# A change to a kernel

A Trainium2 kernel in raw Bass. Each change is traced through the code before it is run; then its result is given, and at the end why.

## The inputs

From the reference program:

~~~python
kernel_name = 'mk_seq_preln_d1_jaxref_r8_34f60e'
_drawn_inputs = setup_inputs
def setup_inputs(seed: int=0):
    np.random.seed(seed)
    _w = jnp.asarray
    def _L0_attn_setup():
        import jax, jax.numpy as jnp
        import numpy as np
        EPS = 1e-05
        NUM_HEADS = 16
        FEATURE_DIM = 16
        CHUNK = 64
        def _phi(x):
            f = x.shape[-1]
            return (x[..., :, None] * x[..., None, :]).reshape(*x.shape[:-1], f * f)
        key = jax.random.key(seed)
        ks = jax.random.split(key, 5)
        b, l, d = (4, 256, 128)
        h, f = (NUM_HEADS, FEATURE_DIM)
        hd = d // h
        scale = 0.02
        return {'hidden_states': jax.random.normal(ks[0], (b, l, d), jnp.float32), 'Wq': jax.random.normal(ks[1], (d, h * f), jnp.float32) * scale, 'Wk': jax.random.normal(ks[2], (d, h * f), jnp.float32) * scale, 'Wv': jax.random.normal(ks[3], (d, h * hd), jnp.float32) * scale, 'Wo': jax.random.normal(ks[4], (h * hd, d), jnp.float32) * scale}
    _L0_attn_in = _L0_attn_setup()
    def _L0_ffn_setup():
        import jax, jax.numpy as jnp
        import numpy as np
        B, S, D, E, K = (4, 256, 128, 8, 2)
        H = 4 * D
        key = jax.random.key(seed)
        ks = jax.random.split(key, 4)
        sc = lambda n: 1.0 / np.sqrt(n)
        return {'x': jax.random.normal(ks[0], (B, S, D), jnp.float32), 'gate_w': jax.random.normal(ks[1], (D, E), jnp.float32) * sc(D), 'gate_b': jnp.zeros((E,), jnp.float32), 'w1': jax.random.normal(ks[2], (E, D, H), jnp.float32) * sc(D), 'b1': jnp.zeros((E, H), jnp.float32), 'w2': jax.random.normal(ks[3], (E, H, D), jnp.float32) * sc(H), 'b2': jnp.zeros((E, D), jnp.float32)}
    _L0_ffn_in = _L0_ffn_setup()
    _d = {'L0_attn_hidden_states': _L0_attn_in['hidden_states'], 'L0_attn_Wq': _L0_attn_in['Wq'], 'L0_attn_Wk': _L0_attn_in['Wk'], 'L0_attn_Wv': _L0_attn_in['Wv'], 'L0_attn_Wo': _L0_attn_in['Wo'], 'L0_ffn_gate_w': _L0_ffn_in['gate_w'], 'L0_ffn_gate_b': _L0_ffn_in['gate_b'], 'L0_ffn_w1': _L0_ffn_in['w1'], 'L0_ffn_b1': _L0_ffn_in['b1'], 'L0_ffn_w2': _L0_ffn_in['w2'], 'L0_ffn_b2': _L0_ffn_in['b2']}
    _x0 = _d['L0_attn_hidden_states']
    _d['L0_attn_hidden_states'] = jax.random.normal(jax.random.fold_in(jax.random.key(seed), 1), (16, 256, 128), dtype=_x0.dtype)
    del _x0
    return _d
def setup_inputs(seed=0):
    import zlib
    import numpy as np
    out = dict(_drawn_inputs(seed))
    spreads = {'L0_ffn_gate_b': (0.0, 0.1), 'L0_ffn_b1': (0.0, 0.1), 'L0_ffn_b2': (0.0, 0.1)}
    factors = {}
    for name, (base, spread) in spreads.items():
        noise = np.random.default_rng([zlib.crc32(name.encode()), seed]).standard_normal(out[name].shape)
        drawn = base * np.exp(spread * noise) if base else spread * noise
        out[name] = jnp.asarray(drawn.astype(out[name].dtype))
    for name, factor in factors.items():
        out[name] = (out[name] * factor).astype(out[name].dtype)
    return out
~~~

## The kernel

This version passes the check below. Parts that the changes do not touch are left out, as marked.

~~~python
import math
import numpy as np
import concourse.bass as bass
from concourse import mybir
from contextlib import ExitStack
def after(engine, semaphore, count):
    if not (isinstance(count, int) and count <= 0):
        engine.wait_ge(semaphore, count)
def attention_moe_kernel(nc, x, Wq, Wk, Wv, Wo, gate_w, gate_b, w1, b1, w2, b2, out):
    fp32 = mybir.dt.float32
    bf16 = mybir.dt.bfloat16
    i32 = mybir.dt.int32
    ALU = mybir.AluOpType
    ACT = mybir.ActivationFunctionType
    AX = mybir.AxisListType
    NB, L, D = x.shape
    P = 128
    NTK = L // P
    H, F, HD = 16, 16, 8
    E, _, FF = w1.shape
    FC = FF // P
    TOK = NB * L
    LN_EPS = 1e-5
    ATT_EPS = 1e-5
    TINY = 1e-30
    Q_SCALE = float(F) ** -0.5
    HG = P // F
    NG = H // HG
    GROUPS = 4
    GH = H // GROUPS
    STRIP = 32
    SUB = 16
    SW = L + P
    PAIR = 2
    NP = NB // PAIR
    PT = PAIR * NTK
    DE = D + E
    ROWW = D + 3
    MEAN, FACTOR, IDCOL = D, D + 1, D + 2
    SHIFT = MEAN
    REGION = TOK + P
    PADDED = 3
    NOWHERE = TOK
    TILES = TOK // P + E - 1
    EARLY = NP - 2
    WAVE = EARLY * PT - (E - 1)
    LENGTH = (WAVE, TILES - WAVE)
    PACK, BITS = 8, 3
    WORDS = -(-max(LENGTH) // PACK)
    WIDE = WORDS * PACK
    XR, W1, Y, XWT = 20, 6, 10, 4
    region = nc.dram_tensor("expert_rows", (E * REGION + P, ROWW), fp32, kind="Internal").ap()
    ctx = ExitStack()
    with ctx:
        def sb(name, shape, dt=fp32):
            return ctx.enter_context(nc.sbuf_tensor(name, shape, dt))
        def sem(name):
            return ctx.enter_context(nc.semaphore(name))
        wq_sb = sb("wq_sb", [P, H * F])
        wk_sb = sb("wk_sb", [P, H * F])
        wv_sb = sb("wv_sb", [P, DE])
        wo_sb = sb("wo_sb", [P, DE])
        woT = sb("woT", [P, D])
        gw_sb = sb("gw_sb", [P, E])
        gb_sb = sb("gb_sb", [P, E])
        w1_t = [sb(f"w1_t{i}", [P, FF]) for i in range(W1)]
        w2_sb = sb("w2_sb", [P, E * FC * D])
        b1_rows = sb("b1_rows", [E * FC, P])
        b1_sb = sb("b1_sb", [P, E * FC])
        b2_sb = sb("b2_sb", [P, E * D])
        ident = sb("ident", [P, P])
        centre = sb("centre", [P, P])
        before = sb("before", [P, P], bf16)
        ones = sb("ones", [P, P], bf16)
        minus_half = sb("minus_half", [P, PAIR, NTK])
# ... lines 76 to 129 left out
        below = sb("below", [1, E, E])
        passed = sb("passed", [1, WIDE, E])
        row_i = [sb(f"row_i{w}", [1, WIDE], i32) for w in range(2)]
        expert_i = [sb(f"expert_i{w}", [1, WORDS], i32) for w in range(2)]
        upto_w = sb("upto_w", [1, E + 1])
        less = sb("less", [1, E])
        step_b = sb("step_b", [1, E])
        tile_row_b = sb("tile_row_b", [1, WIDE])
        xr = [sb(f"xr{i}", [P, ROWW]) for i in range(XR)]
        xw = [sb(f"xw{i}", [P, D]) for i in range(2)]
        xwT = [sb(f"xwT{i}", [P, P]) for i in range(XWT)]
        hT = [sb(f"hT{i}", [P, FF]) for i in range(2)]
        y_sb = [sb(f"y_sb{i}", [P, D]) for i in range(Y)]
        sc = ctx.enter_context(nc.psum_tensor("sc", [P, GH, 512], fp32))
        av, p5, p6, p7 = [ctx.enter_context(nc.psum_tensor(n, [P, 512], fp32)) for n in ("av", "p5", "p6", "p7")]
        projected = p7[:, 0:NTK * DE].rearrange("p (j d) -> p j d", j=NTK)
        counted = p7[:, NTK * DE:NTK * DE + (PT + 1) * E]
        up_bank = [[sc[:, 0, :], sc[:, 1, :]], [sc[:, 2, :], sc[:, 3, :]]]
        xw_bank = p6[:, :]
        down_bank = [av[:, :], p5[:, :]]
        wk_in = sem("wk_in")
        attn_w = sem("attn_w")
        gate_in = sem("gate_in")
        bias_in = sem("bias_in")
        moe_w = sem("moe_w")
        pads_in = sem("pads_in")
        pool_const = sem("pool_const")
# ... lines 157 to 196 left out
        counts_read = sem("counts_read")
        place_step = sem("place_step")
        slots_ready = sem("slots_ready")
        rows_out = [sem(f"rows_out{w}") for w in range(2)]
        table_step = sem("table_step")
        left_ready = sem("left_ready")
        table_ready = [sem(f"table_ready{w}") for w in range(2)]
        xr_in = [sem(f"xr_in{i}") for i in range(XR)]
        xw_ready = sem("xw_ready")
        xwt_done = sem("xwt_done")
        xwT_ready = sem("xwT_ready")
        up_done = sem("up_done")
        hT_low = sem("hT_low")
        hT_high = sem("hT_high")
        w1_in = [sem(f"w1_in{i}") for i in range(W1)]
        b1_done = sem("b1_done")
        b1_ready = sem("b1_ready")
        down_done = sem("down_done")
        y_begun = sem("y_begun")
        y_ready = sem("y_ready")
        y_out = [sem(f"y_out{i}") for i in range(Y)]
        ATTN_WEIGHTS = 3 * 16
        MOE_WEIGHTS = 3 * 16
        PADS = (REGION // (PADDED * P) + 1) * 16
        CORE, LATE, TAIL, LOGITS, CHOICE, SEND = 1, 2, 3, 4, 5, 6
        PERIODS = range(-1, NB + CORE)
        def of(p, lag):
            return p - lag if 0 <= p - lag < NB else None
        def pair_of(p, lag):
            return (p - lag) // PAIR if 0 <= p - lag < NB and (p - lag) % PAIR == 0 else None
        def ln1_count(b):
            return b + 1 if b < PAIR else b // PAIR + PAIR
        def of_pair(t, k):
            return t[:, PAIR * k:PAIR * k + PAIR]
        def flat(ap):
            return ap.rearrange("p b j -> p (b j)")
        def loaded(engine, table, most):
            return nc.values_load_multi_w_load_instructions(
                table, engines=[engine.engine], min_val=0, max_val=most,
                skip_runtime_bounds_check_because="the table's entries are clamped to that range")[1]
        def experts(engine, w):
            engine.wait_ge(table_ready[w], 1)
            words = loaded(engine, expert_i[w][0:1, :], E ** PACK - 1)
            return [(words[t // PACK] >> (BITS * (t % PACK))) & (E - 1) for t in range(LENGTH[w])]
        def written(engine, t):
            if t >= 0:
                engine.wait_ge(y_out[t % Y], 16 * (t // Y + 1))
        block = ctx.enter_context(nc.Block(no_gpsimd_drain=True))
        @block.sync
        def _(sp):
            def load_x(b):
                sp.dma_start(rows[:, b, :, 0:D], x[b].rearrange("(j p) d -> p j d", p=P)).then_inc(x_in[b], 16)
            load_x(0)
            sp.dma_start(wk_sb[:, :], Wk).then_inc(wk_in, 16)
            load_x(1)
            sp.dma_start(wq_sb[:, :], Wq).then_inc(attn_w, 16)
            sp.dma_start(gw_sb[:, :], gate_w).then_inc(gate_in, 16)
            sp.dma_start(wo_sb[:, 0:D], Wo).then_inc(attn_w, 16)
            sp.dma_start(wv_sb[:, 0:D], Wv).then_inc(attn_w, 16)
            for b in range(2, 6):
                load_x(b)
            sp.dma_start(gb_sb[:, :], gate_b.partition_broadcast(P)).then_inc(bias_in, 16)
            for b in range(6, NB):
                load_x(b)
            sp.dma_start(w2_sb[:, :].rearrange("p (e c n) -> p e c n", e=E, c=FC),
                         w2.rearrange("e (c f) n -> f e c n", c=FC)).then_inc(moe_w, 16)
            sp.dma_start(b1_rows[:, :], b1.rearrange("e (c f) -> (e c) f", f=P)).then_inc(moe_w, 16)
            sp.dma_start(b2_sb[:, :], b2.rearrange("e n -> (e n)").partition_broadcast(P)).then_inc(moe_w, 16)
            sp.wait_ge(pool_const, 1)
            regions = region[0:E * REGION, :].rearrange("(e r) w -> e r w", e=E)
            for lo in range(0, REGION, PADDED * P):
                sp.dma_start(regions[:, lo:lo + PADDED * P, :].rearrange("e (p k) w -> p e (k w)", p=P),
                             pad_rows[:, :, :].rearrange("p k w -> p (k w)").unsqueeze(1)
                             .broadcast_to([P, E, PADDED * ROWW])).then_inc(pads_in, 16)
            sp.dma_start(region[E * REGION:E * REGION + P, :], pad_rows[:, 0, :]).then_inc(pads_in, 16)
            def load_w1(t, e):
                after(sp, up_done, t - W1 + 1)
                sp.dma_start(w1_t[t % W1][:, :], w1[bass.ds(e, 1)].rearrange("e d n -> d (e n)")
                             ).then_inc(w1_in[t % W1], 16)
            def load_rows(t, row):
                written(sp, t - XR)
                sp.dma_start(xr[t % XR][:, :], region[bass.ds(row, P), :]).then_inc(xr_in[t % XR], 16)
            e = experts(sp, 0)
            row = loaded(sp, row_i[0][0:1, 0:WAVE], E * REGION)
            for t in range(4):
                load_w1(t, e[t])
            sp.wait_ge(rows_out[0], 16 * EARLY * PT)
            for t in range(WAVE):
                load_rows(t, row[t])
                if t in (3, 5):
                    load_w1((t + 5) // 2, e[(t + 5) // 2])
            for t in range(W1, WAVE):
                load_w1(t, e[t])
            e = e + experts(sp, 1)
            LEAD, SOME = 4, 4
            def places(t):
                t -= WAVE
                return loaded(sp, row_i[1][0:1, t:min(t + SOME, TILES - WAVE)], E * REGION)
            row = row + places(WAVE)
            sp.wait_ge(rows_out[1], 16 * (NP - EARLY) * PT)
            for t in range(WAVE, TILES):
                for n in range(WAVE if t == WAVE else t + LEAD - 1, min(t + LEAD, TILES)):
                    if n == len(row):
                        row = row + places(n)
                    load_rows(n, row[n])
                    if n == WAVE:
                        load_w1(t, e[t])
                if t > WAVE:
                    load_w1(t, e[t])
            for t in range(TILES - Y, TILES):
                written(sp, t)
        @block.scalar
        def _(act):
            def copy_gate():
                act.wait_ge(gate_step, 1)
                nc.scalar.copy(wv_sb[:, D:DE], av[:, 0:E]).then_inc(gate_made, 1)
                act.wait_ge(gate_step, 2)
                nc.scalar.copy(woT[:, :], p7[:, 0:D]).then_inc(gate_made, 1)
            def copy_gated_output():
                act.wait_ge(gate_step, 3)
                nc.scalar.copy(wo_sb[:, D:DE], av[:, 0:E]).then_inc(gate_made, 1)
            def square(b, g):
                act.wait_ge(scored, GROUPS * b + g + 1)
                after(act, av_done, GROUPS * (b - 1) + g + 1)
                nc.scalar.activation(scores[g][:, :, :, :].rearrange("p c a t -> p c (a t)"), sc[:, :, 0:SW],
                                     ACT.Square, scale=Q_SCALE).then_inc(squared, 1)
            def exponent(k):
                act.wait_ge(shifted_ready, k + 1)
                after(act, onehot_ready, k)
                nc.scalar.activation(expo[:, :, :], shifted[:, :, :], ACT.Exp).then_inc(expo_ready, 1)
            def copy_xnT(b):
                act.wait_ge(tn_done, b + 1)
                after(act, v_done, b - 1)
                nc.scalar.copy(xnT[b % 2][:, :], p6[:, 0:L]).then_inc(xnT_ready, 1)
            def copy_q(b):
                act.wait_ge(q_done, b + 1)
                after(act, scored, GROUPS * (b - 1))
                nc.scalar.copy(q_sb[b % 2][:, :], p6[:, :]).then_inc(q_ready, 1)
            def copy_u(b):
                act.wait_ge(av_done, GROUPS * (b + 1))
                after(act, tu_done, b)
                nc.scalar.copy(u_sb[:, :], av[:, :]).then_inc(u_ready, 1)
            def copy_oT(b):
                act.wait_ge(to_done, b + 1)
                after(act, wo_done, b)
                nc.scalar.copy(oT[:, :], p7[:, 0:L]).then_inc(oT_ready, 1)
            copy_xnT(0)
            copy_q(0)
# ... lines 345 to 361 left out
                    square(core, 2)
                if nxt is not None and nxt > 0:
                    copy_xnT(nxt)
                if core is not None:
                    square(core, 3)
                if p == NB:
                    exponent(NP - 2)
                if late is not None:
                    copy_oT(late)
            def copy_xwT(t):
                act.wait_ge(xwt_done, t + 1)
                after(act, up_done, t - XWT + 1)
                nc.scalar.copy(xwT[t % XWT][:, :], xw_bank[:, 0:P]).then_inc(xwT_ready, 1)
            def normalise(t):
                act.wait_ge(xr_in[t % XR], 16 * (t // XR + 1))
                after(act, xwt_done, t - 1)
                nc.scalar.activation(xw[t % 2][:, :], xr[t % XR][:, 0:D], ACT.Identity, bias=xr[t % XR][:, MEAN:MEAN + 1],
                                     scale=xr[t % XR][:, FACTOR:FACTOR + 1]).then_inc(xw_ready, 1)
            def relu_low(t, e):
                act.wait_ge(up_done, t + 1)
                after(act, down_done, t - 1)
                for c in range(FC // 2):
                    ins = nc.scalar.activation(hT[t % 2][:, c * P:(c + 1) * P], up_bank[t % 2][0][:, c * P:(c + 1) * P],
                                               ACT.Relu, bias=b1_sb[:, bass.ds(e * FC + c, 1)])
                ins.then_inc(hT_low, 1)
            act.wait_ge(b1_done, 1)
            nc.scalar.copy(b1_sb[:, :], xw_bank[:, 0:E * FC]).then_inc(b1_ready, 1)
            e = experts(act, 0)
            normalise(0)
            normalise(1)
            copy_xwT(0)
            copy_xwT(1)
            copy_u(NB - 1)
            normalise(2)
            act.wait_ge(b1_ready, 1)
            for t in range(TILES):
                relu_low(t, e[t])
                if t + 2 < TILES:
                    copy_xwT(t + 2)
                if t + 3 < TILES:
                    normalise(t + 3)
                if t == 1:
                    copy_oT(NB - 1)
                if t == 5:
                    exponent(NP - 1)
                if t == WAVE - 3:
                    e = e + experts(act, 1)
        @block.gpsimd
        def _(pool):
            nc.gpsimd.memset(ident[:, :], 0.0)
            nc.gpsimd.memset(before[:, :], 1.0)
            nc.gpsimd.memset(ones[:, :], 1.0)
            nc.gpsimd.memset(minus_half[:, :, :], -0.5)
            nc.gpsimd.memset(ties[:, :, :], -TINY)
            nc.gpsimd.memset(base[:, :], -float(REGION))
            nc.gpsimd.iota(parity_i[:, :], pattern=[[0, 1]], base=0, channel_multiplier=1).then_inc(pool_step, 1)
            pool.wait_ge(pool_step, 1)
            nc.gpsimd.affine_select(out=ident[:, :], in_=ident[:, :], compare_op=ALU.not_equal, fill=1.0,
                                    base=0, pattern=[[-1, P]], channel_multiplier=1).then_inc(pool_step, 1)
            nc.gpsimd.affine_select(out=before[:, :], in_=before[:, :], compare_op=ALU.is_gt, fill=0.0,
                                    base=0, pattern=[[1, P]], channel_multiplier=-1)
            nc.gpsimd.affine_select(out=ties[:, :, :], in_=ties[:, :, :], compare_op=ALU.is_gt, fill=TINY,
                                    base=0, pattern=[[1, E], [-1, E]], channel_multiplier=0)
            nc.gpsimd.iota(number1_i[:, :], pattern=[[1, E]], base=1, channel_multiplier=0)
            nc.gpsimd.iota(tile_i[:, :], pattern=[[1, WIDE]], base=0, channel_multiplier=0).then_inc(pool_step, 1)
            pool.wait_ge(pool_step, 3)
            nc.gpsimd.tensor_copy(number1[:, :], number1_i[:, :])
            nc.gpsimd.tensor_copy(tile_no[:, :], tile_i[:, :])
            def mask(b, g):
                pool.wait_ge(squared, GROUPS * b + g + 1)
                nc.gpsimd.affine_select(out=scores[g][:, :, 0:2, :], in_=scores[g][:, :, 0:2, :],
                                        compare_op=ALU.is_ge, fill=0.0, base=0,
                                        pattern=[[0, GH], [0, 2], [1, P]], channel_multiplier=-1).then_inc(masked, 1)
            def norm1_root(n, at):
                pool.wait_ge(ln1_stats, n)
                nc.gpsimd.tensor_scalar_add(ve1[:, at, :], mv1[:, at, :, 1], LN_EPS).then_inc(ln1_var, 1)
                pool.wait_ge(ln1_var, n)
                nc.gpsimd.tensor_tensor(rstd1[:, at, :], ve1[:, at, :], minus_half[:, 0:at.stop - at.start, :],
                                        ALU.pow).then_inc(ln1_rstd, 1)
            def norm2_root(k):
                pool.wait_ge(ln2_stats, PAIR * k + PAIR)
                nc.gpsimd.tensor_scalar_add(of_pair(ve2, k), of_pair(rows, k)[:, :, :, FACTOR],
                                            LN_EPS).then_inc(ln2_var, 1)
                pool.wait_ge(ln2_var, k + 1)
                nc.gpsimd.tensor_tensor(of_pair(rstd2, k), of_pair(ve2, k), minus_half[:, :, :],
                                        ALU.pow).then_inc(ln2_rstd, 1)
            def scatter(b):
                pool.wait_ge(slots_ready, b // PAIR + 1)
                if b == 0:
                    pool.wait_ge(pads_in, PADS)
                for j in range(NTK):
                    nc.gpsimd.indirect_dma_start(
                        out=region, out_offset=bass.IndirectOffsetOnAxis(ap=slot_i[:, b, j:j + 1], axis=0),
                        in_=rows[:, b, j, :], in_offset=None).then_inc(rows_out[b // (PAIR * EARLY)], 16)
            nc.gpsimd.memset(pad_rows[:, :, :], 0.0)
            nc.gpsimd.iota(rows[:, :, :, IDCOL].bitcast(i32), pattern=[[L, NB], [P, NTK]], base=0,
                           channel_multiplier=1).then_inc(pool_step, 1)
            pool.wait_ge(pool_step, 4)
            nc.gpsimd.memset(pad_rows[:, :, IDCOL].bitcast(i32), NOWHERE).then_inc(pool_const, 1)
            for b in range(PAIR):
                norm1_root(b + 1, slice(b, b + 1))
            def send_result(t):
                pool.wait_ge(y_ready, t + 1)
                nc.gpsimd.indirect_dma_start(
                    out=out.rearrange("b l d -> (b l) d"),
                    out_offset=bass.IndirectOffsetOnAxis(ap=xr[t % XR][:, IDCOL:IDCOL + 1].bitcast(i32), axis=0),
                    in_=y_sb[t % Y][:, :], in_offset=None,
                    bounds_check=TOK - 1, oob_is_err=False).then_inc(y_out[t % Y], 16)
            for p in PERIODS:
                core, send, roots1, logits = of(p, CORE), of(p, SEND), pair_of(p, -3), pair_of(p, LOGITS)
                if p == NB:
# ... lines 473 to 480 left out
                    mask(core, 1)
                if logits is not None and p < NB:
                    norm2_root(logits)
                if core is not None:
                    mask(core, 2)
                if send is not None and p < NB:
                    scatter(send)
                if core is not None:
                    mask(core, 3)
            scatter(NB - 4)
            norm2_root(NP - 1)
            scatter(NB - 3)
            for t in range(TILES):
                if t == 8:
                    scatter(NB - 2)
                    scatter(NB - 1)
                send_result(t)
        @block.vector
        def _(dve):
            def norm1_stats(batches, n):
                for b in batches:
                    dve.wait_ge(x_in[b], 16)
                    for j in range(NTK):
                        ins = nc.vector.bn_stats(stats1[:, b, j, :], rows[:, b, j, 0:D])
                ins.then_inc(ln1_step, 1)
                dve.wait_ge(ln1_step, n)
                for b in batches:
                    for j in range(NTK):
                        ins = nc.vector.bn_aggr(mv1[:, b, j, :], stats1[:, b, j, :])
                ins.then_inc(ln1_stats, 1)
            def norm1_apply(b):
                dve.wait_ge(ln1_rstd, ln1_count(b))
                after(dve, tn_done, b - 1)
                for j in range(NTK):
                    ins = nc.vector.tensor_scalar(xn[b % 2][:, j, :], rows[:, b, j, 0:D], mv1[:, b, j, 0:1],
                                                  rstd1[:, b, j:j + 1], ALU.subtract, ALU.mult)
                ins.then_inc(xn_ready, 1)
                nc.vector.tensor_tensor(std1[:, b, :], ve1[:, b, :], rstd1[:, b, :], ALU.mult)
# ... lines 519 to 543 left out
            def part_k(b):
                dve.wait_ge(k_done, b + 1)
                after(dve, scored, GROUPS * (b - 1))
                for r in range(2):
                    ins = nc.vector.tensor_scalar(k_sb[b % 2][r][:, :], p5[:, :], parity[:, r:r + 1], None, ALU.mult)
                ins.then_inc(k_ready, 1)
            def place_v(b):
# ... lines 551 to 556 left out
                nc.vector.tensor_tensor(raw_x[:, b, :, :], projected[:, :, D:DE],
                                        std1[:, b, :].unsqueeze(2).broadcast_to([P, NTK, E]),
                                        ALU.mult).then_inc(v_ready, 1)
            def divide(b):
                dve.wait_ge(tu_done, b + 1)
# ... lines 562 to 567 left out
                nc.vector.tensor_tensor(o_sb[:, :, :, :].rearrange("p j g (h d) -> p (j g) h d", d=HD),
                                        heads[:, :, :, 0:HD],
                                        rden[:, :, :].unsqueeze(3).broadcast_to([P, NG * NTK, HG, HD]),
                                        ALU.mult).then_inc(o_ready, 1)
            def residual(b):
                dve.wait_ge(wo_done, b + 1)
                nc.vector.tensor_tensor(rows[:, b, :, 0:D], projected[:, :, 0:D], rows[:, b, :, 0:D], ALU.add)
                dve.wait_ge(v_ready, b + 1)
                nc.vector.tensor_tensor(raw[:, b, :, :], projected[:, :, D:DE], raw_x[:, b, :, :],
                                        ALU.add).then_inc(x2_ready, 1)
            def norm2_stats(b):
                dve.wait_ge(x2_ready, b + 1)
                for j in range(NTK):
                    ins = nc.vector.bn_stats(stats2[:, b, j, :], rows[:, b, j, 0:D])
                ins.then_inc(ln2_step, 1)
                dve.wait_ge(ln2_step, b + 1)
                for j in range(NTK):
                    ins = nc.vector.bn_aggr(rows[:, b, j, MEAN:FACTOR + 1], stats2[:, b, j, :])
                ins.then_inc(ln2_stats, 1)
            def wide(ap):
                return ap.unsqueeze(2).broadcast_to([P, PT, E])
            def shared(ap):
                return ap.unsqueeze(1).broadcast_to([P, PT, E])
            def logits_then(k, n, ins):
                ins.then_inc(logit_step, 1)
                dve.wait_ge(logit_step, 7 * k + n)
            def route_logits(k):
                def then(n, ins):
                    logits_then(k, n, ins)
# ... lines 597 to 605 left out
                def then(n, ins):
                    logits_then(k, n, ins)
# ... lines 608 to 611 left out
            def route_best(k):
                def then(n, ins):
                    logits_then(k, n, ins)
                then(6, nc.vector.reduce_sum(rank[:, :, :], ahead[:, :, :, :], AX.X))
                then(7, nc.vector.scalar_tensor_tensor(out=best[:, :, :], in0=rank[:, :, :], scalar=1.5,
                                                       in1=shared(number1[:, :]), op0=ALU.is_lt, op1=ALU.mult))
            def choice_then(k, n, ins):
                ins.then_inc(route_step, 1)
                dve.wait_ge(route_step, 5 * k + n)
            def route_sum(k):
                def then(n, ins):
                    choice_then(k, n, ins)
                dve.wait_ge(expo_ready, k + 1)
                then(1, nc.vector.reduce_sum(esum[:, :], expo[:, :, :], AX.X))
                then(2, nc.vector.reciprocal(rsum[:, :], esum[:, :]))
            def route_score(k):
                def then(n, ins):
                    choice_then(k, n, ins)
# ... lines 630 to 633 left out
            def route_onehot(k):
                after(dve, prefix_done, k)
                nc.vector.tensor_tensor(onehot[:, PT:2 * PT, :], key[:, :, :], wide(chosen[:, :]),
                                        ALU.is_equal).then_inc(onehot_ready, 1)
                dve.wait_ge(onehot_ready, k + 1)
                nc.vector.tensor_tensor(picked[:, 0, :, :], onehot[:, PT:2 * PT, :], score[:, :, :], ALU.mult)
            def route_place(k):
                dve.wait_ge(prefix_done, k + 1)
                nc.vector.tensor_tensor(place[:, :, :], counted[:, 0:PT * E].rearrange("p (j e) -> p j e", j=PT),
                                        shared(base[:, :]), ALU.add).then_inc(place_step, 1)
                dve.wait_ge(place_step, 4 * k + 1)
                nc.vector.tensor_tensor(base[:, :], base[:, :], counted[:, PT * E:(PT + 1) * E],
                                        ALU.add).then_inc(counts_read, 1)
            def place_then(k, n, ins):
                ins.then_inc(place_step, 1)
                dve.wait_ge(place_step, 4 * k + n)
            def route_taken(k):
                def then(n, ins):
                    place_then(k, n, ins)
                then(2, nc.vector.tensor_tensor(picked[:, 1, :, :], onehot[:, PT:2 * PT, :], place[:, :, :], ALU.mult))
                then(3, nc.vector.reduce_sum(taken[:, :, :], picked[:, :, :, :], AX.X))
            def route_rows(k):
                def then(n, ins):
                    place_then(k, n, ins)
# ... lines 658 to 663 left out
                nc.vector.scalar_tensor_tensor(out=flat(of_pair(slot_i, k)), in0=chosen[:, :], scalar=float(REGION),
                                               in1=taken[:, 1, :], op0=ALU.mult, op1=ALU.add).then_inc(slots_ready, 1)
            ts = [0]
            def tabled(ins):
                ts[0] += 1
                ins.then_inc(table_step, 1)
                dve.wait_ge(table_step, ts[0])
            def table_parts(bank):
# ... lines 672 to 677 left out
                return parts
            def over_tiles(ap):
                return ap.unsqueeze(1).broadcast_to([1, WIDE, E])
            def whole(lacking):
                return (P - 1 if lacking else 0) / P - 0.5 + 0.5 / P
# ... lines 683 to 698 left out
            def tiles_before(parts):
                ntile, step, cum = parts[0:3]
                tabled(nc.vector.tensor_tensor(below[:, :, :], upto[:, :, :],
                                               ntile.unsqueeze(1).broadcast_to([1, E, E]), ALU.mult))
                tabled(nc.vector.reduce_sum(cum, below[:, :, :], AX.X))
            def tiles_passed(parts):
                step, cum, tile_e, skipped = parts[1], parts[2], parts[4], parts[5]
                tabled(nc.vector.tensor_tensor(passed[:, :, :], tile_no[:, :].unsqueeze(2).broadcast_to([1, WIDE, E]),
                                               over_tiles(cum), ALU.is_ge))
                nc.vector.reduce_sum(tile_e, passed[:, :, :], AX.X)
                tabled(nc.vector.tensor_tensor(skipped, passed[:, :, :], over_tiles(step), ALU.mult))
# ... lines 710 to 715 left out
            def table_done(parts, w, at):
                skip, weighted, packed, t_row = parts[6:10]
                nc.vector.reduce_sum(packed, weighted, AX.X)
                tabled(nc.vector.tensor_tensor(t_row, skip, at[:, :], ALU.add))
                nc.vector.tensor_scalar(row_i[w][:, :], t_row, float(E * REGION), None, ALU.min)
                nc.vector.tensor_copy(expert_i[w][:, :], packed).then_inc(table_ready[w], 1)
            def first_left(parts):
                cum, had, first_b, more = parts[2], parts[3], parts[4][:, 0:1], parts[6][:, 0:E]
# ... lines 724 to 732 left out
                nc.vector.tensor_tensor(tile_row_b[:, :], tile_row[:, :], first_b.broadcast_to([1, WIDE]),
                                        ALU.add).then_inc(left_ready, 1)
            first, second = table_parts(p6), table_parts(p7)
            for p in PERIODS:
# ... lines 737 to 776 left out
            def relu_high(t, e):
                dve.wait_ge(up_done, t + 1)
                after(dve, down_done, t - 1)
                for c in range(FC // 2, FC):
                    at = (c - FC // 2) * P
                    ins = nc.vector.tensor_scalar(hT[t % 2][:, c * P:(c + 1) * P], up_bank[t % 2][1][:, at:at + P],
                                                  b1_sb[:, bass.ds(e * FC + c, 1)], 0.0, ALU.add, ALU.max)
                ins.then_inc(hT_high, 1)
            def begin_y(t, e):
                written(dve, t - Y)
                nc.vector.tensor_tensor(y_sb[t % Y][:, :], xr[t % XR][:, 0:D], b2_sb[:, bass.ds(e * D, D)],
                                        ALU.add).then_inc(y_begun, 1)
            def end_y(t):
                dve.wait_ge(down_done, t + 1)
                dve.wait_ge(y_begun, t + 1)
                nc.vector.tensor_tensor(y_sb[t % Y][:, :], down_bank[t % 2][:, 0:D], y_sb[t % Y][:, :],
                                        ALU.add).then_inc(y_ready, 1)
            def late_piece(t):
                k = NP - 1
                if t == 0:
                    divide(NB - 1)
                    route_place(k - 1)
                    route_taken(k - 1)
                if t == 1:
                    route_rows(k - 1)
                if t == 2:
                    residual(NB - 1)
                    norm2_stats(NB - 1)
                if t == 4:
                    route_logits(k)
                if t == 5:
                    route_ahead(k)
                if t == 6:
                    route_best(k)
                    route_sum(k)
                if t == 7:
                    route_score(k)
                    route_onehot(k)
                if t == 8:
                    route_place(k)
                    route_taken(k)
                if t == 9:
                    route_rows(k)
                    second_counts(second)
                if t == 10:
                    dve.wait_ge(left_ready, 1)
                    tiles_before(second)
                    tiles_passed(second)
                if t == 11:
                    tiles_packed(second)
                    table_done(second, 1, tile_row_b)
            route_sum(NP - 2)
            residual(NB - 2)
            route_score(NP - 2)
            route_onehot(NP - 2)
            norm2_stats(NB - 2)
            e = experts(dve, 0)
            dve.wait_ge(b1_ready, 1)
            for t in range(TILES):
                relu_high(t, e[t])
                if t:
                    end_y(t - 1)
                begin_y(t, e[t])
                late_piece(t)
                if t == WAVE - 3:
                    e = e + experts(dve, 1)
            end_y(TILES - 1)
        @block.tensor
        def _(pe):
            def mm(o, l, r, start=True, stop=True):
                return nc.tensor.matmul(o, lhsT=l, rhs=r, start=start, stop=stop)
            def transpose(o, i):
                return nc.tensor.transpose(o, i, ident[:, :])
            def score_group(b, g):
# ... lines 851 to 855 left out
                for c in range(GH):
                    strip = slice(STRIP * c, STRIP * (c + 1))
                    mm(sc[:, c, P:SW], k[strip, at:at + P], q[strip, at:at + L])
                for c in range(GH):
# ... lines 860 to 862 left out
            def weigh(b, g):
                gg, r = g // 2, g % 2
                pe.wait_ge(masked, GROUPS * b + g + 1)
                if g == 0:
                    pe.wait_ge(v_ready, b + 1)
                    after(pe, u_ready, b)
                    if b == 0:
                        pe.wait_ge(gate_made, 3)
                v, half = v_ext[b % 2], gg * L
                for c in range(GH):
                    mm(av[STRIP * c:STRIP * (c + 1), half:half + L], v[:, 0, r, GH * gg + c, :],
                       scores[g][:, c, 1:3, :], start=r == 0, stop=False)
                for c in range(GH):
                    last = mm(av[STRIP * c:STRIP * (c + 1), half + P:half + L], v[:, 1, r, GH * gg + c, :],
                              scores[g][:, c, 0, :], start=False, stop=r == 1)
                last.then_inc(av_done, 1)
            def transpose_u(b):
                pe.wait_ge(u_ready, b + 1)
                after(pe, k_ready, min(b + 3, NB))
                for g in range(NG):
                    for j in range(NTK):
                        c = j * NG + g
                        last = transpose(p5[:, c * P:(c + 1) * P], u_sb[:, g * L + j * P:g * L + (j + 1) * P])
                last.then_inc(tu_done, 1)
# ... lines 887 to 892 left out
            def project_q(b):
                pe.wait_ge(xnT_ready, b + 1)
                for g in range(NG):
                    last = mm(p6[:, g * L:(g + 1) * L], wq_sb[:, g * P:(g + 1) * P], xnT[b % 2][:, :])
                last.then_inc(q_done, 1)
            def project_k(b):
                after(pe, o_ready, b - 2)
                for g in range(NG):
                    last = mm(p5[:, g * L:(g + 1) * L], wk_sb[:, g * P:(g + 1) * P], xnT[b % 2][:, :])
                last.then_inc(k_done, 1)
# ... lines 903 to 908 left out
            def transpose_o(b):
                pe.wait_ge(o_ready, b + 1)
                after(pe, x2_ready, b)
                after(pe, v_ready, min(b + 3, NB))
                after(pe, counts_read, (b + LATE - CHOICE) // PAIR + 1)
                for j in range(NTK):
                    last = transpose(p7[:, j * P:(j + 1) * P], o_sb[:, j, :, :].rearrange("p g n -> p (g n)"))
                last.then_inc(to_done, 1)
            def project_o(b):
                pe.wait_ge(oT_ready, b + 1)
                for j in range(NTK):
                    last = mm(projected[:, j, :], oT[:, j * P:(j + 1) * P], wo_sb[:, :])
                last.then_inc(wo_done, 1)
            def prefix(k):
                pe.wait_ge(onehot_ready, k + 1)
                pe.wait_ge(x2_ready, min(PAIR * k + CHOICE - TAIL + 1, NB))
                mm(counted, before[:, :], onehot[:, PT:2 * PT + 1, :], stop=False)
                for n in range(1, PT + 1):
                    last = mm(counted, ones[:, :], onehot[:, PT - n:2 * PT + 1 - n, :], start=False, stop=n == PT)
                last.then_inc(prefix_done, 1)
            def centre_gate():
                pe.wait_ge(gate_in, 16)
                mm(av[:, 0:E], centre[:, :], gw_sb[:, :]).then_inc(gate_step, 1)
                transpose(p7[:, 0:D], wo_sb[:, 0:D]).then_inc(gate_step, 1)
            def gate_output():
                pe.wait_ge(gate_made, 2)
                mm(av[:, 0:E], woT[:, :], wv_sb[:, D:DE]).then_inc(gate_step, 1)
# ... lines 936 to 970 left out
                    transpose_xn(nxt)
                if core is not None:
                    score_group(core, 3)
                    if p == NB:
                        transpose_o(late)
                    weigh(core, 0)
                    weigh(core, 1)
                if late is not None and p < NB:
                    transpose_o(late)
            def transpose_xw(t):
                pe.wait_ge(xw_ready, t + 1)
                after(pe, xwT_ready, t)
                transpose(xw_bank[:, 0:P], xw[t % 2][:, :]).then_inc(xwt_done, 1)
            def go_up(t):
                pe.wait_ge(w1_in[t % W1], 16 * (t // W1 + 1))
                pe.wait_ge(xwT_ready, t + 1)
                if t == 0:
                    pe.wait_ge(squared, GROUPS * NB)
                after(pe, hT_low, t - 1)
                after(pe, hT_high, t - 1)
                for c in range(FC):
                    at = (c % (FC // 2)) * P
                    last = mm(up_bank[t % 2][c // (FC // 2)][:, at:at + P], w1_t[t % W1][:, c * P:(c + 1) * P],
                              xwT[t % XWT][:, :])
                last.then_inc(up_done, 1)
            def go_down(t, e):
                pe.wait_ge(hT_low, t + 1)
                pe.wait_ge(hT_high, t + 1)
                after(pe, y_ready, t - 1)
                if t == 0:
                    pe.wait_ge(u_ready, NB)
                if t == 1:
                    pe.wait_ge(o_ready, NB)
                for c in range(FC):
                    last = mm(down_bank[t % 2][:, 0:D], hT[t % 2][:, c * P:(c + 1) * P],
                              w2_sb[:, bass.ds(e * (FC * D) + c * D, D)], start=c == 0, stop=c == FC - 1)
                last.then_inc(down_done, 1)
            pe.wait_ge(moe_w, MOE_WEIGHTS)
            pe.wait_ge(left_ready, 1)
            nc.tensor.transpose(xw_bank[:, 0:E * FC], b1_rows[:, :], ident[0:E * FC, 0:E * FC]).then_inc(b1_done, 1)
            project_o(NB - 2)
            weigh(NB - 1, 2)
            e = experts(pe, 0)
            weigh(NB - 1, 3)
            pe.wait_ge(b1_ready, 1)
            transpose_xw(0)
            transpose_xw(1)
            for t in range(TILES):
                go_up(t)
                if t == WAVE:
                    e = e + experts(pe, 1)
                if t == 0:
                    transpose_u(NB - 1)
                    prefix(NP - 2)
                if t + 2 < TILES:
                    transpose_xw(t + 2)
                if t:
                    go_down(t - 1, e[t - 1])
                if t == 8:
                    prefix(NP - 1)
                if t == 1:
                    transpose_o(NB - 1)
                if t == 2:
                    project_o(NB - 1)
            go_down(TILES - 1, e[TILES - 1])
_INS = ['L0_attn_hidden_states', 'L0_attn_Wq', 'L0_attn_Wk', 'L0_attn_Wv', 'L0_attn_Wo', 'L0_ffn_gate_w',
        'L0_ffn_gate_b', 'L0_ffn_w1', 'L0_ffn_b1', 'L0_ffn_w2', 'L0_ffn_b2']
def kernel(**inputs):
# ... lines 1039 to 1044 left out
    for name in _INS:
        a = _np.ascontiguousarray(inputs[name])
        arrays[f"in_{name}"] = a
        args.append(nc.dram_tensor(f"in_{name}", a.shape, _mybir.dt.from_np(a.dtype), kind="ExternalInput").ap())
    shape = inputs[_INS[0]].shape
    args.append(nc.dram_tensor("out_0", shape, _mybir.dt.float32, kind="ExternalOutput").ap())
# ... lines 1051 to 1054 left out
~~~

## The check

Each version is built for the chip and then run in the instruction-level simulator with its race detector on. The run must end, and the outputs must be finite and agree with the reference within bounds. A version can fail by a data race, a semaphore race, a deadlock, NaN or inf, wrong values, a read of memory that it has not written, or a refusal by the build. The simulator fills memory that was never written with NaN and refuses most reads of bytes that still belong to an earlier tile.

## Change 1, to the kernel above

~~~diff
--- before.py
+++ after.py
@@ -48,8 +48,9 @@
     PACK, BITS = 8, 3
     WORDS = -(-max(LENGTH) // PACK)
     WIDE = WORDS * PACK
-    XR, W1, Y, XWT = 20, 6, 10, 4
+    XR, W1, Y, XWT, XW, XB = 20, 3, 10, 4, 4, 6
     region = nc.dram_tensor("expert_rows", (E * REGION + P, ROWW), fp32, kind="Internal").ap()
+    turned = nc.dram_tensor("turned_rows", (TILES, D // STRIP, P, STRIP), fp32, kind="Internal").ap()
     ctx = ExitStack()
     with ctx:
         def sb(name, shape, dt=fp32):
@@ -63,6 +64,7 @@
         woT = sb("woT", [P, D])
         gw_sb = sb("gw_sb", [P, E])
         gb_sb = sb("gb_sb", [P, E])
+        w1_sb = sb("w1_sb", [P, E * FF])
         w1_t = [sb(f"w1_t{i}", [P, FF]) for i in range(W1)]
         w2_sb = sb("w2_sb", [P, E * FC * D])
         b1_rows = sb("b1_rows", [E * FC, P])
@@ -136,7 +138,8 @@
         step_b = sb("step_b", [1, E])
         tile_row_b = sb("tile_row_b", [1, WIDE])
         xr = [sb(f"xr{i}", [P, ROWW]) for i in range(XR)]
-        xw = [sb(f"xw{i}", [P, D]) for i in range(2)]
+        xw = [sb(f"xw{i}", [P, D]) for i in range(XW)]
+        xb = [sb(f"xb{i}", [P, P]) for i in range(XB)]
         xwT = [sb(f"xwT{i}", [P, P]) for i in range(XWT)]
         hT = [sb(f"hT{i}", [P, FF]) for i in range(2)]
         y_sb = [sb(f"y_sb{i}", [P, D]) for i in range(Y)]
@@ -203,12 +206,13 @@
         table_ready = [sem(f"table_ready{w}") for w in range(2)]
         xr_in = [sem(f"xr_in{i}") for i in range(XR)]
         xw_ready = sem("xw_ready")
-        xwt_done = sem("xwt_done")
+        xw_out = [sem(f"xw_out{i}") for i in range(XW)]
+        xb_in = [sem(f"xb_in{i}") for i in range(XB)]
         xwT_ready = sem("xwT_ready")
         up_done = sem("up_done")
         hT_low = sem("hT_low")
         hT_high = sem("hT_high")
-        w1_in = [sem(f"w1_in{i}") for i in range(W1)]
+        w1_ready = sem("w1_ready")
         b1_done = sem("b1_done")
         b1_ready = sem("b1_ready")
         down_done = sem("down_done")
@@ -216,7 +220,7 @@
         y_ready = sem("y_ready")
         y_out = [sem(f"y_out{i}") for i in range(Y)]
         ATTN_WEIGHTS = 3 * 16
-        MOE_WEIGHTS = 3 * 16
+        MOE_WEIGHTS = 4 * 16
         PADS = (REGION // (PADDED * P) + 1) * 16
         CORE, LATE, TAIL, LOGITS, CHOICE, SEND = 1, 2, 3, 4, 5, 6
         PERIODS = range(-1, NB + CORE)
@@ -260,6 +264,7 @@
                 load_x(b)
             sp.dma_start(w2_sb[:, :].rearrange("p (e c n) -> p e c n", e=E, c=FC),
                          w2.rearrange("e (c f) n -> f e c n", c=FC)).then_inc(moe_w, 16)
+            sp.dma_start(w1_sb[:, :].rearrange("p (e n) -> p e n", e=E), w1.rearrange("e d n -> d e n")).then_inc(moe_w, 16)
             sp.dma_start(b1_rows[:, :], b1.rearrange("e (c f) -> (e c) f", f=P)).then_inc(moe_w, 16)
             sp.dma_start(b2_sb[:, :], b2.rearrange("e n -> (e n)").partition_broadcast(P)).then_inc(moe_w, 16)
             sp.wait_ge(pool_const, 1)
@@ -269,29 +274,33 @@
                              pad_rows[:, :, :].rearrange("p k w -> p (k w)").unsqueeze(1)
                              .broadcast_to([P, E, PADDED * ROWW])).then_inc(pads_in, 16)
             sp.dma_start(region[E * REGION:E * REGION + P, :], pad_rows[:, 0, :]).then_inc(pads_in, 16)
-            def load_w1(t, e):
-                after(sp, up_done, t - W1 + 1)
-                sp.dma_start(w1_t[t % W1][:, :], w1[bass.ds(e, 1)].rearrange("e d n -> d (e n)")
-                             ).then_inc(w1_in[t % W1], 16)
             def load_rows(t, row):
                 written(sp, t - XR)
                 sp.dma_start(xr[t % XR][:, :], region[bass.ds(row, P), :]).then_inc(xr_in[t % XR], 16)
-            e = experts(sp, 0)
+            def store_rows(t):
+                sp.wait_ge(xw_ready, t + 1)
+                sp.dma_start(turned[t].rearrange("a q j -> q a j"),
+                             xw[t % XW][:, :].rearrange("q (a j) -> q a j", j=STRIP)).then_inc(xw_out[t % XW], 16)
+            def load_blocks(t):
+                sp.wait_ge(xw_out[t % XW], 16 * (t // XW + 1))
+                after(sp, xwT_ready, t - XB + 1)
+                sp.dma_start(xb[t % XB][:, :],
+                             turned[t].rearrange("a (i b) j -> (a i) (b j)", i=STRIP)).then_inc(xb_in[t % XB], 16)
+            sp.wait_ge(table_ready[0], 1)
             row = loaded(sp, row_i[0][0:1, 0:WAVE], E * REGION)
-            for t in range(4):
-                load_w1(t, e[t])
             sp.wait_ge(rows_out[0], 16 * EARLY * PT)
             for t in range(WAVE):
                 load_rows(t, row[t])
-                if t in (3, 5):
-                    load_w1((t + 5) // 2, e[(t + 5) // 2])
-            for t in range(W1, WAVE):
-                load_w1(t, e[t])
-            e = e + experts(sp, 1)
-            LEAD, SOME = 4, 4
+            for t in range(WAVE):
+                store_rows(t)
+                if t:
+                    load_blocks(t - 1)
+            load_blocks(WAVE - 1)
+            LEAD, SOME = 5, 4
             def places(t):
                 t -= WAVE
                 return loaded(sp, row_i[1][0:1, t:min(t + SOME, TILES - WAVE)], E * REGION)
+            sp.wait_ge(table_ready[1], 1)
             row = row + places(WAVE)
             sp.wait_ge(rows_out[1], 16 * (NP - EARLY) * PT)
             for t in range(WAVE, TILES):
@@ -299,10 +308,10 @@
                     if n == len(row):
                         row = row + places(n)
                     load_rows(n, row[n])
-                    if n == WAVE:
-                        load_w1(t, e[t])
+                store_rows(t)
                 if t > WAVE:
-                    load_w1(t, e[t])
+                    load_blocks(t - 1)
+            load_blocks(TILES - 1)
             for t in range(TILES - Y, TILES):
                 written(sp, t)
         @block.scalar
@@ -368,15 +377,9 @@
                     exponent(NP - 2)
                 if late is not None:
                     copy_oT(late)
-            def copy_xwT(t):
-                act.wait_ge(xwt_done, t + 1)
-                after(act, up_done, t - XWT + 1)
-                nc.scalar.copy(xwT[t % XWT][:, :], xw_bank[:, 0:P]).then_inc(xwT_ready, 1)
-            def normalise(t):
-                act.wait_ge(xr_in[t % XR], 16 * (t // XR + 1))
-                after(act, xwt_done, t - 1)
-                nc.scalar.activation(xw[t % 2][:, :], xr[t % XR][:, 0:D], ACT.Identity, bias=xr[t % XR][:, MEAN:MEAN + 1],
-                                     scale=xr[t % XR][:, FACTOR:FACTOR + 1]).then_inc(xw_ready, 1)
+            def copy_w1(t, e):
+                after(act, up_done, t - W1 + 1)
+                nc.scalar.copy(w1_t[t % W1][:, :], w1_sb[:, bass.ds(e * FF, FF)]).then_inc(w1_ready, 1)
             def relu_low(t, e):
                 act.wait_ge(up_done, t + 1)
                 after(act, down_done, t - 1)
@@ -387,25 +390,20 @@
             act.wait_ge(b1_done, 1)
             nc.scalar.copy(b1_sb[:, :], xw_bank[:, 0:E * FC]).then_inc(b1_ready, 1)
             e = experts(act, 0)
-            normalise(0)
-            normalise(1)
-            copy_xwT(0)
-            copy_xwT(1)
+            copy_w1(0, e[0])
             copy_u(NB - 1)
-            normalise(2)
+            copy_w1(1, e[1])
             act.wait_ge(b1_ready, 1)
             for t in range(TILES):
                 relu_low(t, e[t])
-                if t + 2 < TILES:
-                    copy_xwT(t + 2)
-                if t + 3 < TILES:
-                    normalise(t + 3)
                 if t == 1:
                     copy_oT(NB - 1)
                 if t == 5:
                     exponent(NP - 1)
                 if t == WAVE - 3:
                     e = e + experts(act, 1)
+                if t + 2 < TILES:
+                    copy_w1(t + 2, e[t + 2])
         @block.gpsimd
         def _(pool):
             nc.gpsimd.memset(ident[:, :], 0.0)
@@ -460,6 +458,13 @@
             nc.gpsimd.memset(pad_rows[:, :, IDCOL].bitcast(i32), NOWHERE).then_inc(pool_const, 1)
             for b in range(PAIR):
                 norm1_root(b + 1, slice(b, b + 1))
+            AHEAD = 4
+            def normalise(t):
+                pool.wait_ge(xr_in[t % XR], 16 * (t // XR + 1))
+                if t >= XW:
+                    pool.wait_ge(xw_out[t % XW], 16 * (t // XW))
+                nc.gpsimd.tensor_scalar(xw[t % XW][:, :], xr[t % XR][:, 0:D], xr[t % XR][:, FACTOR:FACTOR + 1],
+                                        xr[t % XR][:, MEAN:MEAN + 1], ALU.mult, ALU.add).then_inc(xw_ready, 1)
             def send_result(t):
                 pool.wait_ge(y_ready, t + 1)
                 nc.gpsimd.indirect_dma_start(
@@ -490,11 +495,15 @@
             scatter(NB - 4)
             norm2_root(NP - 1)
             scatter(NB - 3)
+            for t in range(AHEAD):
+                normalise(t)
             for t in range(TILES):
                 if t == 8:
                     scatter(NB - 2)
                     scatter(NB - 1)
                 send_result(t)
+                if t + AHEAD < TILES:
+                    normalise(t + AHEAD)
         @block.vector
         def _(dve):
             def norm1_stats(batches, n):
@@ -791,6 +800,11 @@
                 dve.wait_ge(y_begun, t + 1)
                 nc.vector.tensor_tensor(y_sb[t % Y][:, :], down_bank[t % 2][:, 0:D], y_sb[t % Y][:, :],
                                         ALU.add).then_inc(y_ready, 1)
+            def turn(t):
+                dve.wait_ge(xb_in[t % XB], 16 * (t // XB + 1))
+                after(dve, up_done, t - XWT + 1)
+                nc.vector.transpose(xwT[t % XWT][:, :].rearrange("p (i b) -> p b i", i=STRIP),
+                                    xb[t % XB][:, :].rearrange("p (b j) -> p b j", j=STRIP)).then_inc(xwT_ready, 1)
             def late_piece(t):
                 k = NP - 1
                 if t == 0:
@@ -832,11 +846,15 @@
             norm2_stats(NB - 2)
             e = experts(dve, 0)
             dve.wait_ge(b1_ready, 1)
+            turn(0)
+            turn(1)
             for t in range(TILES):
                 relu_high(t, e[t])
                 if t:
                     end_y(t - 1)
                 begin_y(t, e[t])
+                if t + 2 < TILES:
+                    turn(t + 2)
                 late_piece(t)
                 if t == WAVE - 3:
                     e = e + experts(dve, 1)
@@ -977,12 +995,8 @@
                     weigh(core, 1)
                 if late is not None and p < NB:
                     transpose_o(late)
-            def transpose_xw(t):
-                pe.wait_ge(xw_ready, t + 1)
-                after(pe, xwT_ready, t)
-                transpose(xw_bank[:, 0:P], xw[t % 2][:, :]).then_inc(xwt_done, 1)
             def go_up(t):
-                pe.wait_ge(w1_in[t % W1], 16 * (t // W1 + 1))
+                pe.wait_ge(w1_ready, t + 1)
                 pe.wait_ge(xwT_ready, t + 1)
                 if t == 0:
                     pe.wait_ge(squared, GROUPS * NB)
@@ -1013,8 +1027,6 @@
             e = experts(pe, 0)
             weigh(NB - 1, 3)
             pe.wait_ge(b1_ready, 1)
-            transpose_xw(0)
-            transpose_xw(1)
             for t in range(TILES):
                 go_up(t)
                 if t == WAVE:
@@ -1022,8 +1034,6 @@
                 if t == 0:
                     transpose_u(NB - 1)
                     prefix(NP - 2)
-                if t + 2 < TILES:
-                    transpose_xw(t + 2)
                 if t:
                     go_down(t - 1, e[t - 1])
                 if t == 8:
~~~

### Trace

1. The diff, in order.
- Constants: W1 goes 6 to 3; XW=4 and XB=6 are new. DRAM `turned` is (TILES, 4, 128, 32).
- SBUF: `w1_sb` is new at 16 KiB per partition, `w1_t` loses 6 KiB, `xw` gains 1 KiB, `xb` adds 3 KiB.
- Semaphores: `xw_out[4]`, `xb_in[6]` and `w1_ready` come in; `xwt_done` and `w1_in[6]` go. MOE_WEIGHTS becomes 64.
- SP: loads `w1_sb`; drops `load_w1`; gains `store_rows` and `load_blocks`; LEAD is 5.
- ACT: `copy_w1` replaces `normalise` and `copy_xwT`.
- Pool: `normalise` is placed after `scatter(NB - 3)` and then inside the send loop.
- DVE: `turn(0)`, `turn(1)` precede the loop, and `turn(t + 2)` follows `begin_y`.
- PE: `transpose_xw` goes; `go_up` waits on `w1_ready`.

2. Numbers. NB=16, NTK=2, PAIR=2, NP=8, PT=4, E=8, EARLY=6. WAVE = 24-7 = 17, TOK=4096, TILES = 32+7 = 39. LENGTH = (17, 22), WIDE=24.

3. Space. Growth is 16-6+1+3 = 14 KiB per partition. Lines 76 to 129 hold more allocations, so the total cannot be formed.

4. Weights. Are the bytes of `w1_sb` present when ACT copies them? `moe_w` now gets four increments of 16, and PE waits `MOE_WEIGHTS`=64 before `b1_done`. ACT waits `b1_done` before `copy_w1(0, e[0])`. Only the full count is used, which the Trainium skill's DMA page requires. Closed.

5. `w1_t` slots. `copy_w1(3)` waits `up_done` >= 3-3+1 = 1, so go_up(0) has left slot 0. `copy_w1(38)`, issued at t=36, waits 36; go_up(35) is the last reader of slot 2 and raises `up_done` to 36. The list `e` grows at t=14, before the first need of e[17] at t=15. Closed.

6. Is the layout right? The store puts turned[a,q,j] = xw[q,32a+j]. The load puts xb[32a+i, 32b+j] = turned[a,4i+b,j] = xw[4i+b,32a+j]. The Trainium skill's VectorE page gives DVE transpose as independent 32x32 blocks in SBUF. Block (a,b) turned lands at xwT[32a+j, 4i+b] = xw[4i+b,32a+j], which is the full transpose. The destination step is 4 elements inside the tile. Values close.

7. `normalise` on Pool: xr times FACTOR plus the MEAN column is the same affine form as the removed Identity activation. All operands are SBUF fp32, so Pool never touches PSUM. It waits `xr_in`. Slot reuse of `xw` waits `xw_out[t%4]` >= 16*(t//4): 16 for t=4, 144 for t=38. Closed.

8. `xb` and `turned` ordering. `load_blocks(t)` waits the full `xw_out` count before reading DRAM. Slot 0 is reused at t=6 after `xwT_ready` >= 1. `xwT` slot 0 is reused at t=4 after `up_done` >= 1. The reload of `xr` for t=20 waits `y_out` of tile 0, and tile 0's result depends on normalise(0) through `xw_ready`, `xb_in`, `xwT_ready` and `up_done`. No race in these.

9. Steady-state progress. Does DVE wait for itself? `turn(t+2)` needs `load_blocks(t+2)`, which SP issues after `store_rows(t+3)`. That needs `normalise(t+3)`, which Pool issues after `send_result(t-1)`, which waits `y_ready` >= t. `end_y(t-1)` stands before `turn(t+2)` in the same DVE trip. For a middle trip t=5: turn(7), store(8), normalise(8), send_result(4), end_y(4) in trip 5. This part closes, with no slack.

10. The start. Can Pool reach `normalise(0)` before DVE needs it? Pool's order is `scatter(NB - 4)`, `norm2_root(NP - 1)`, `scatter(NB - 3)`, then `normalise(0..3)`. `scatter(12)` executes `pool.wait_ge(slots_ready, b // PAIR + 1)`, that is >= 7.
- `slots_ready` rises once per `route_rows(k)`. The seventh is k=6, and its printed call is in `late_piece(1)`: `route_rows(k - 1)` with k=7.
- DVE reaches `late_piece(1)` only after `turn(0)`, `turn(1)`, and trip 0.
- `turn(0)` waits `xb_in[0]` >= 16, from `load_blocks(0)`. SP issues that at its t=1 trip, after `store_rows(0)` and `store_rows(1)`; `store_rows(0)` waits `xw_ready` >= 1.
- `xw_ready` is raised only by Pool's `normalise`, behind `scatter(12)`.

The circle is Pool (slots_ready 7), DVE (xb_in[0]), SP (xw_ready 1), Pool.

11. Could the left-out DVE lines 737 to 776 raise `slots_ready` to 7 earlier? The count needs pair 6's placement. `route_place(6)` waits `prefix_done` >= 7, from `prefix(NP - 2)` on PE. That waits `onehot_ready` >= 7, from the printed `route_onehot(NP - 2)`, which comes after the period loop. `prefix(NP - 2)` also stands after `go_up(0)`, which waits `xwT_ready` >= 1, supplied only by `turn(0)`. So an early seventh increment is impossible by the printed lines as well, and PE joins the same circle.

12. What made the old order work? ACT normalised and PE transposed, neither behind Pool's scatters. `rows_out[0]` needs 16*24=384 from batches 0 to 11, all independent of pair 6, so the first-wave rows could load and tiles 0 and 1 could run before scatter(12). SP still passes that wait now, then stops at `store_rows(0)`.

13. A second circle exists. At Pool's t=8, `scatter(NB - 2)` waits `slots_ready` >= 8, from `route_rows(7)` in `late_piece(9)`. Before it in DVE trip 9 stands `turn(11)`, needing `load_blocks(11)`, behind `store_rows(12)`, which needs `xw_ready` >= 13. Pool has then issued only 4+8 = 12 normalises. This one would stop the run even if the first did not.

14. Weighing. The circle in step 10 is set by queue order and counts alone, so it holds on every schedule, before any MoE tile starts. Step 13 is a later one of the same kind. Races and values closed; a space refusal is possible but unsupported by the printed lines. The forecast is a hang: Pool on `slots_ready`, SP on `xw_ready`, DVE on `xb_in[0]`, PE on `xwT_ready`, ACT on `up_done`.

Verdict before the run: it deadlocks (chance of passing: 2 in 100).

### Result

The version deadlocked.

~~~text
DeadlockException: Deadlock detected!
simulate(): machine quiescent with 7 timeline(s) still parked — deadlock:
  Core 0: DVE waits for SP, SP waits for PL, PL waits for DVE.
  Core 0: DVE is stuck at I-3628 (StreamTranspose, kernel.py:806): xb_in0 (Sem196) is 0 and must be >= 16. SP I-218 (DMACopy, kernel.py:287) would add 16, but comes 2 instructions after I-214, where SP is stuck; 6 more instructions would add to it.
  Core 0: SP is stuck at I-214 (DMACopy, kernel.py:282): xw_ready (Sem191) is 0 and must be >= 1. PL I-2414 (TensorScalarPtr, kernel.py:466) would add 1, but comes 10 instructions after I-2397, where PL is stuck; 38 more instructions would add to it.
  Core 0: PL is stuck at I-2397 (RegisterMove, just before kernel.py:451): slots_ready (Sem164) is 6 and must be >= 7. DVE I-3710 (TensorScalarPtr, kernel.py:673) would add 1, but comes 32 instructions after I-3628, where DVE is stuck; 1 more instruction would add to it.
  Core 0: ACT is stuck at I-8584 (FusedRegOps, just before kernel.py:387): up_done (Sem203) is 0 and must be >= 1. PE I-6831 (Matmult, kernel.py:865) would add 1, but comes 4 instructions after I-6827, where PE is stuck; 38 more instructions would add to it.
  Core 0: PE is stuck at I-6827 (EventSemaphore, just before kernel.py:865): xwT_ready (Sem202) is 0 and must be >= 1. DVE I-3628 (StreamTranspose, kernel.py:806) would add 1, but DVE is stuck at it; 38 more instructions would add to it.
~~~

## Trying a fix

Step 10 found this: PL holds at `slots_ready` 6 of 7, SP at `xw_ready` 0, DVE at `xb_in0` 0, with PE and ACT behind. Step 13's second circle is mended too, and `norm2_root(NP - 1)` must follow `normalise(5)`, because `turn(4)` precedes `late_piece(2)`.

~~~diff
--- before.py
+++ after.py
@@ -493,11 +493,12 @@
                 if core is not None:
                     mask(core, 3)
-            scatter(NB - 4)
-            norm2_root(NP - 1)
-            scatter(NB - 3)
             for t in range(AHEAD):
                 normalise(t)
             for t in range(TILES):
-                if t == 8:
+                if t == 2:
+                    scatter(NB - 4)
+                    norm2_root(NP - 1)
+                    scatter(NB - 3)
+                if t == 9:
                     scatter(NB - 2)
                     scatter(NB - 1)
~~~

Pool trip 2 follows `normalise(5)`, enough for `late_piece(2)`; `norm2_root` still precedes `late_piece(4)`. Trip 9 follows `normalise(12)`, enough for `turn(11)` and `late_piece(9)`, and precedes `normalise(17)`, which needs every late scatter. No buffer or count changes. The remaining risks are left-out waits and the first run of the strided DVE transpose; the printed order closes, so a pass is likely. Chance of passing: 84 in 100.

The patched version passed the check.

The run confirms that the patched Pool order ends with right values; it was not run on a chip. The patch cures the fault by changing the order itself, with `AHEAD = 4` kept. The two moves in it, of the scatters for batches 12 and 13 with `norm2_root(NP - 1)` to trip 2 and of the last two scatters to trip 9, were not tested apart. It gives up issuing batches 12 and 13 before the first results, and 14 and 15 before `send_result(8)`. The forecast's link from `norm2_root` to `late_piece(4)` rests on left-out lines.

## Why change 1 failed

The rule comes from the code: on an in-order queue, a wait cannot be met by work queued behind it, or by work that waits on such work. The passing kernel has the same scatter waits. There ACT normalised and PE transposed, so tiles 0 and 1 did not need Pool to get past `scatter(NB - 4)`. A chip would hang too, since the Trainium skill's page on debugging hangs lists unsatisfiable semaphore waits as a cause.

The trace in hindsight. The deciding step is 10, whose circle is the one reported. Step 14 also names correctly all five waits that the message lists.

Step 11 reasons around left-out DVE lines, and the reported count settles that doubt. The space question of step 3 is settled too, as the version was built and simulated.

The second circle of step 13 was not reached in the failing run. Recounted, it holds: 4+8 = 12 normalises against the 13 that `store_rows(12)` needs. The patched version lacks it, because at trip 9 Pool has issued 4+9 = 13.

Step 10 stops at `turn(0)`. It does not mention `turn(3)`, which also precedes `late_piece(1)` and needs five normalises, nor the wait of `norm2_root(NP - 1)`, which through `turn(4)` needs six. At Pool's trip 2 the patched version has issued 4+2 = 6.

To carry over. When a stage moves onto an engine whose in-order queue already holds waits, trace each of those waits back to its producer and check that it does not need work queued later on that engine. Then count how many items must be issued ahead of each such wait; here that is five before `scatter(NB - 4)`, six before `norm2_root(NP - 1)` and thirteen before `scatter(NB - 2)`. Check the other side as well: the late scatters must still precede `normalise(17)`, whose rows wait for all of them.
